# A change to a kernel

A Trainium2 kernel in raw Bass. Each change is traced through the code before it is run; then its result is given, and at the end why.

## The inputs

From the reference program:

~~~python
kernel_name = 'mk_macaron_d1_jaxref_r8_1d2403'
_drawn_inputs = setup_inputs
def setup_inputs(seed: int=0):
    np.random.seed(seed)
    _w = jnp.asarray
    def _L0_attn_setup():
        import jax, jax.numpy as jnp
        import numpy as np
        FP32_EPS = 1.1920929e-07
        def rms_norm(x):
            return x * jax.lax.rsqrt(jnp.mean(x * x, axis=-1, keepdims=True) + FP32_EPS)
        key = jax.random.key(seed)
        k1, k2, k3, k4 = jax.random.split(key, 4)
        n_embd, n_qkv = (128, 128)
        B, T = (4, 1024)
        def casted_init(k, out_f, in_f):
            s = 3.0 ** 0.5 * in_f ** (-0.5)
            return jax.random.uniform(k, (out_f, in_f), jnp.float32, -s, s)
        return {'x': jax.random.normal(k1, (B, T, n_embd), jnp.float32), 'w_qkv': casted_init(k2, 3 * n_qkv, n_embd), 'w_swiglu': casted_init(k3, 2 * n_embd, n_qkv), 'w_out': casted_init(k4, n_embd, n_embd)}
    _L0_attn_in = _L0_attn_setup()
    def _L0_ffn_setup():
        import jax, jax.numpy as jnp
        import numpy as np
        B, S, D, F, E, NS, K = (2, 128, 128, 512, 8, 8, 2)
        FS = F // NS
        key = jax.random.key(seed)
        ks = jax.random.split(key, 8)
        scale = 0.02
        return {'hidden_states': jax.random.normal(ks[0], (B, S, D), jnp.float32), 'gate_W': jax.random.normal(ks[1], (E, D), jnp.float32) * scale, 'w1_e': jax.random.normal(ks[2], (E, D, F), jnp.float32) * scale, 'w3_e': jax.random.normal(ks[3], (E, D, F), jnp.float32) * scale, 'w2_e': jax.random.normal(ks[4], (E, F, D), jnp.float32) * scale, 'w1_s': jax.random.normal(ks[5], (NS, D, FS), jnp.float32) * scale, 'w3_s': jax.random.normal(ks[6], (NS, D, FS), jnp.float32) * scale, 'w2_s': jax.random.normal(ks[7], (NS, FS, D), jnp.float32) * scale}
    _L0_ffn_in = _L0_ffn_setup()
    _d = {'L0_attn_x': _L0_attn_in['x'], 'L0_attn_w_qkv': _L0_attn_in['w_qkv'], 'L0_attn_w_swiglu': _L0_attn_in['w_swiglu'], 'L0_attn_w_out': _L0_attn_in['w_out'], 'L0_ffn_gate_W': _L0_ffn_in['gate_W'], 'L0_ffn_w1_e': _L0_ffn_in['w1_e'], 'L0_ffn_w3_e': _L0_ffn_in['w3_e'], 'L0_ffn_w2_e': _L0_ffn_in['w2_e'], 'L0_ffn_w1_s': _L0_ffn_in['w1_s'], 'L0_ffn_w3_s': _L0_ffn_in['w3_s'], 'L0_ffn_w2_s': _L0_ffn_in['w2_s']}
    _x0 = _d['L0_attn_x']
    _d['L0_attn_x'] = jax.random.normal(jax.random.fold_in(jax.random.key(seed), 1), (16, 256, 128), dtype=_x0.dtype)
    del _x0
    return _d
def setup_inputs(seed=0):
    import zlib
    import numpy as np
    out = dict(_drawn_inputs(seed))
    spreads = {}
    factors = {'L0_attn_w_qkv': 5.879,
     'L0_attn_w_swiglu': 5.195,
     'L0_attn_w_out': 5.105,
     'L0_ffn_gate_W': 8.0,
     'L0_ffn_w1_e': 8.0,
     'L0_ffn_w3_e': 8.0,
     'L0_ffn_w2_e': 8.0,
     'L0_ffn_w1_s': 8.0,
     'L0_ffn_w3_s': 8.0,
     'L0_ffn_w2_s': 8.0}
    for name, (base, spread) in spreads.items():
        noise = np.random.default_rng([zlib.crc32(name.encode()), seed]).standard_normal(out[name].shape)
        drawn = base * np.exp(spread * noise) if base else spread * noise
        out[name] = jnp.asarray(drawn.astype(out[name].dtype))
    for name, factor in factors.items():
        out[name] = (out[name] * factor).astype(out[name].dtype)
    return out
~~~

## The kernel

This version passes the check below. Parts that the changes do not touch are left out, as marked.

~~~python
import concourse.bass as bass
from concourse import mybir
from contextlib import ExitStack
P = 128
D = 128
NT = 4096
TILES = NT // P
E = 8
TOPK = 2
F = 512
FT = F // P
CH = 4
CHUNKS = TILES // CH
SEQ = 256
BATCHES = NT // SEQ
TB = SEQ // P
TILES_R = TOPK * NT // P + E
GT = 4
GROUPS = TILES_R // GT
BATCH = 4
DEEP = 4
BATCHES_P = TOPK * TILES // BATCH
# ... lines 23 to 26 left out
WPARTS = E * F // WCOLS
# ... lines 28 to 31 left out
RANK_STEP = [n + 6 for n in TAKEN]
PLAN = [{n + 10 + step: 1 + step % 2 for step in range(11)} for n in TAKEN]
# ... lines 34 to 40 stand in the diff
ACT_STAGES = [("tanh_g", 8), ("gate_results", 0), ("denominator", 6), ("copy_yT", 7), ("copy_anT", 4),
              ("weights", 5), ("squares", 4)]
PE_STAGES = [("cumulate", 6), ("transpose_y", 7), ("project", 9), ("transpose_xn", 4), ("qkv", 4),
             ("swiglu", 7)]
LN_STEPS = {}
for c in range(CHUNKS - 1):
    added = CH // TB * (c + 1) + dict(DVE_STAGES)["add_attention"]
    LN_STEPS.setdefault(max(BATCHES + max(c - 1, 0), added), []).append(c)
POOL_END = BATCHES + max(lag for _, lag in POOL_STAGES)
POOL_AHEAD = sum(len(chunks) for k, chunks in LN_STEPS.items() if k < POOL_END)
LN_AHEAD = sum(len(chunks) for chunks in LN_STEPS.values())
# ... lines 52 to 58 left out
class Step:
    def __init__(self, r, u, unroll, first):
        self.r, self.u, self.unroll, self.first = r, u, unroll, first
        self.i = r * unroll + u
    @classmethod
    def of(cls, i, unroll):
        return cls(i // unroll, i % unroll, unroll, i)
    def past(self, n):
        return self.first >= n or not isinstance(self.r, int)
    def over(self, n):
        return self.r * (self.unroll // n) + self.u // n
def pipelined(eng, stages, count, unroll, guard=2, at=None, straight=False):
    deepest = max(d for _, d in stages)
    head = count if straight else -(-(deepest + guard) // unroll) * unroll
    def static(k):
        if at and k in at:
            at[k]()
        for stage, d in stages:
            i = k - d
            if 0 <= i < count:
                stage(Step.of(i, unroll))
    for k in range(min(head, count)):
        static(k)
    if count > head:
        with eng.Fori(0, (count - head) // unroll) as r:
            for u in range(unroll):
                for stage, d in stages:
                    k = head + u - d
                    stage(Step(r + k // unroll, k % unroll, unroll, k))
    for k in range(count, count + deepest):
        static(k)
# ... lines 90 to 96 left out
def macaron(nc, x, w_qkvT, w_swigluT, w_outT, gateT, w1_e, w3_e, w2_e, w1_s, w3_s, w2_s, out):
    ctx = ExitStack()
    with ctx:
# ... lines 100 to 106 left out
        results = nc.dram_tensor("results", [(TOPK * TILES + TILES_R) * P, D], fp32, kind="Internal").ap()
        def overlaid(*groups):
            handles = {}
            for group in groups[:-1]:
                with ExitStack() as lent:
                    for name, shape, dt in group:
                        handles[name] = lent.enter_context(nc.sbuf_tensor(name, shape, dt))
            for name, shape, dt in groups[-1]:
                handles[name] = sb(name, shape, dt)
# ... lines 116 to 123 stand in the diff
        W13S, W13SL = memory["W13S"], memory["W13SL"]
        W2S = sb("W2S", [P, FT, D])
# ... lines 126 to 132 left out
        before = sb("before", [P, P], bf16)
        ones16 = sb("ones16", [P, P], bf16)
        rev_e = sb("rev_e", [P, E])
# ... lines 136 to 161 left out
        gates = sb("gates", [P, TOPK, TILES])
# ... lines 163 to 175 left out
        memory = overlaid(
            [("xTH", [P, 2, GT, P], fp32r), ("xTL", [P, 2, GT, P], fp32r)],
            [(name, [P, TILES, E], fp32) for name in ("logit", "prob", "cand", "onehot0", "onehot1")] +
            [(name, [P, E, TILES], fp32) for name in ("tot", "cum", "excl", "pick", "need")] +
            [("tile_cmp", [P, TILES_R, E], fp32)])
# ... lines 181 to 192 left out
        memory = overlaid(
            [("rows", [P, 2, GT, D], fp32),
             ("hr", [P, 2, F], fp32),
             ("hT", [P, 2, FT, P], fp32),
             ("yout", [P, 2, GT, D], fp32)],
            [("XN", [P, TILES, D], fp32)])
        rows = memory["rows"]
        hr = memory["hr"]
# ... lines 201 to 203 left out
        memory = overlaid(
            [("Y", [P, 4, TOPK, TB, D], fp32)],
            [("hs", [P, 2, FT, CH * P], fp32),
             ("silu", [P, 2, F], fp32),
             ("at_place", [P, DEEP, BATCH, P], bf16),
             ("in_tile", [P, 2, BATCH, TILES_R], bf16),
             ("pair", [P, DEEP, BATCH, 2, TILES_R], bf16)])
        Y = memory["Y"]
        hs = memory["hs"]
# ... lines 213 to 216 left out
        memory = overlaid(
            [("xn", [P, 2, TB, D], fp32),
# ... lines 219 to 225 left out
             ("ya", [P, 2, TB, D], fp32),
             ("yT", [P, 2, TB * P], fp32),
# ... lines 228 to 234 stand in the diff
        anT = memory["anT"]
        sq = memory["sq"]
# ... lines 237 to 244 left out
        ag = memory["ag"]
        ha = memory["ha"]
# ... lines 247 to 253 stand in the diff
        psT = ps("psT", [P, 512])
        psY = ps("psY", [P, 512])
# ... lines 256 to 288 left out
        g_full = sem("g_full")
        u_full = sem("u_full")
        silu_done = sem("silu_done")
        h_done = sem("h_done")
        sh_full = sem("sh_full")
        sh_added = sem("sh_added")
# ... lines 295 to 305 left out
        y_in = [sem(f"y_in{p}") for p in range(4)]
        yf_in = [sem(f"yf_in{c}") for c in range(CHUNKS)]
        y_scaled = sem("y_scaled")
        add_link = sem("add_link")
        last_link = sem("last_link")
        last_link_pool = sem("last_link_pool")
        last_added = sem("last_added")
        last_added_pool = sem("last_added_pool")
        routed_added = sem("routed_added")
        half_added = sem("half_added")
        out_sent = sem("out_sent")
# ... lines 317 to 343 left out
        psQKV = [psG, psH]
        last_y = [psY, psT]
# ... lines 346 to 353 stand in the diff
                return
            with eng.register() as wanted:
# ... lines 356 to 359 left out
        out_v = out.rearrange("(i p) d -> p i d", p=P)
        tokens_v = tokens.rearrange("(i p) d -> p i d", p=P)
        results_v = results[0:TOPK * NT, :].rearrange("(k i p) d -> p k i d", k=TOPK, p=P)
        @block.sync
        def _(sp):
            for c in range(CHUNKS):
                sp.dma_start(X[:, c * CH:(c + 1) * CH, :], x_v[:, c * CH:(c + 1) * CH, :]).then_inc(x_in[c], 16)
                if c == 1:
                    for dst, src in ((GATE[:, :], gateT), (W13S[:, 0, :], w1_s), (W13S[:, 1, :], w3_s),
                                     (W2S[:, :, :], w2_s.rearrange("(j p) d -> p j d", p=P))):
                        sp.dma_start(dst, src).then_inc(small_in, 16)
            for dst, src in ((W13[:, 0, :], w1_e), (W13[:, 1, :], w3_e), (W2[:, :], w2_e)):
                sp.dma_start(dst, src).then_inc(experts_in, 16)
            for dst, src in ((WQKV[:, :], w_qkvT), (WSW[:, :], w_swigluT), (WOUT[:, :], w_outT)):
                sp.dma_start(dst, src).then_inc(attn_in, 16)
            for l in range(2):
                def keep_tokens(s):
                    sp.wait_ge(xn_done, s.i + (l * CHUNKS + 1))
                    chunk = bass.ds(s.i * CH, CH)
                    sp.dma_start(tokens_v[:, chunk, :], XN[:, chunk, :]).then_inc(tokens_out, 16)
                pipelined(sp, [(keep_tokens, 0)], CHUNKS, 2)
                for p in range(2):
                    sp.wait_ge(y_sent[p], 16 * TILES_R // 2 * (l + 1))
                if l == 1:
                    for c in range(CHUNKS):
# ... lines 385 to 398 stand in the diff
            pool.memset(ones[:, :], 1.0).then_inc(consts, 1)
            pool.memset(ones16[:, :], 1.0).then_inc(consts, 1)
# ... lines 401 to 406 left out
            pool.affine_select(out=ident[:, :], in_=ident[:, :], compare_op=ALU.not_equal, fill=1.0,
                               base=0, pattern=[[-1, P]], channel_multiplier=1).then_inc(consts, 1)
            pool.affine_select(out=upto[:, :], in_=upto[:, :], compare_op=ALU.is_ge, fill=0.0,
                               base=0, pattern=[[1, P]], channel_multiplier=-1).then_inc(consts, 1)
            pool.affine_select(out=before[:, :], in_=before[:, :], compare_op=ALU.is_gt, fill=0.0,
                               base=0, pattern=[[1, P]], channel_multiplier=-1).then_inc(consts, 1)
# ... lines 413 to 420 left out
            pool.iota(tile_starts[:, :], pattern=[[P, TILES]], base=0, channel_multiplier=0,
                      allow_small_or_imprecise_dtypes=True).then_inc(consts, 1)
            pool.iota(tile_no[:, :], pattern=[[1, TILES_R]], base=0, channel_multiplier=0,
                      allow_small_or_imprecise_dtypes=True).then_inc(consts, 1)
            pool.wait_ge(consts, CONSTS)
            def scale_ln(l, s):
                pool.wait_ge(ln_stat, s.i + (l * CHUNKS + 1))
                pool.tensor_tensor(ln_rstd[:, s.u, :], ln_var[:, s.u, :], minus_half[:, 0:CH], ALU.pow)\
                    .then_inc(ln_scaled, 1)
            def add_routed(s):
# ... lines 431 to 436 stand in the diff
                pool.tensor_tensor(xs, xs, Y[:, s.u % 4, 1, :, :], ALU.add).then_inc(routed_added, 1)
            for l in range(2):
                def low_xnT(s):
                    wait_apart(pool, xnT_high, s.i + (l * CHUNKS + 1))
                    chunk = bass.ds(s.i * CH * P, CH * P)
                    pool.tensor_tensor(XNTL[:, chunk], XNT[:, chunk], XNTH[:, chunk].bitcast(fp32), ALU.subtract)\
# ... lines 443 to 454 left out
                if l == 0:
                    pool.wait_ge(experts_in, 48)
                    for j in range(2 * WPARTS):
                        w, cols = j % 2, bass.ds(j // 2 * WCOLS, WCOLS)
                        pool.tensor_copy(W13H[:, w, cols], W13[:, w, cols]).then_inc(w_high, 1)
# ... lines 460 to 473 left out
                def send_results(s):
# ... lines 475 to 477 left out
                    else:
                        pool.wait_ge(y_sent[s.u], 16 * GT * (GROUPS // 2 * (l + 1) - 1))
                    for t in range(GT):
                        tile = s.i * GT + t
                        if last and t < GT - 1:
                            pool.wait_ge(y_part, (GT - 1) * l + t + 1)
# ... lines 484 to 493 left out
                def mean_square(s):
# ... lines 495 to 504 left out
                    pool.tensor_tensor(at_eps[:, u, :, :], at_ms[:, u, 2, :].unsqueeze(1).to_broadcast([P, 2, TB]),
                                       rms_eps[:, :, :], ALU.mult).then_inc(rms_terms, 1)
                def residual(s):
                    wait_apart(pool, xn_ready, s.i + 1)
                    xs = X[:, bass.ds(s.i * TB, TB), :]
                    pool.tensor_tensor(xs, xs, xn[:, s.u % 2, :, :], ALU.add).then_inc(xres_done, 1)
                def qkv_rsqrt(s):
# ... lines 512 to 516 left out
                    pool.tensor_tensor(ms[:, 0:2, :], qk_ss[:, s.u % 2, :, :], at_eps[:, s.u % 2, :, :], ALU.add)\
# ... lines 518 to 521 left out
                if l == 0:
                    stages = {"qkv_rsqrt": qkv_rsqrt, "add_routed": add_routed, "residual": residual,
                              "at_rsqrt": at_rsqrt, "mean_square": mean_square}
                    def scale_ahead(chunks):
                        def run():
# ... lines 527 to 535 stand in the diff
                ys, xs = YF[:, :, chunk, :], X[:, chunk, :]
                link.then(pool.tensor_tensor(ys, ys, gates[:, :, chunk].unsqueeze(3).to_broadcast([P, TOPK, CH, D]),
                                             ALU.mult))
                link.then(pool.tensor_tensor(xs, xs, ys[:, 0, :, :], ALU.add))
                pool.tensor_tensor(xs, xs, ys[:, 1, :, :], ALU.add).then_inc(last_added_pool, 1)
        @block.vector
        def _(dve):
# ... lines 543 to 548 left out
            def stats(l, s):
                if l == 0:
                    dve.wait_ge(x_in[s.i], 16)
                else:
                    dve.wait_ge(at_added, CH // TB * (s.i + 1))
                base = 2 * CHUNKS * l
# ... lines 555 to 557 left out
                dve.wait_ge(ln_link, base + 2 * s.i + 1)
                for t in range(CH):
                    i = dve.bn_aggr(ln_mv[:, s.u % 2, t, :], ln_stats[:, s.u % 2, t, :])
                i.then_inc(ln_link, 1)
                dve.wait_ge(ln_link, base + 2 * s.i + 2)
                dve.tensor_scalar(ln_var[:, s.u % 2, :], ln_mv[:, s.u % 2, :, 1], LN_EPS, None, ALU.add)\
                   .then_inc(ln_stat, 1)
            def normalise(l, s):
                dve.wait_ge(ln_scaled, s.i + (l * CHUNKS + 1))
                for t in range(CH):
                    i = dve.tensor_scalar(XN[:, s.i * CH + t, :], X[:, s.i * CH + t, :],
                                          ln_mv[:, s.u % 2, t, 0:1], ln_rstd[:, s.u % 2, t:t + 1],
# ... lines 570 to 583 stand in the diff
                    dve.scalar_tensor_tensor(xs, psH[:, c % 2, :], 0.25 / NS, xs, ALU.mult, ALU.add)\
                       .then_inc(sh_added, 1)
                done = [0]
# ... lines 587 to 595 stand in the diff
                        stats(l, Step.of(c, 2))
                    if 0 < c <= CHUNKS and (l == 0 or c >= LN_AHEAD):
                        normalise(l, Step.of(c - 1, 2))
# ... lines 599 to 667 left out
                def batch(b):
                    at = slice(b * BATCH, (b + 1) * BATCH)
# ... lines 670 to 674 left out
                    dve.tensor_tensor(in_tile[:, b % 2, :, :], column[:, 0:TILES_R].unsqueeze(1).to_broadcast(cmp3),
                                      wide(pos_part[:, 1, at], cmp3), ALU.is_equal).then_inc(tile_made, 1)
# ... lines 677 to 680 left out
                def experts():
# ... lines 682 to 687 left out
                    dve.tensor_scalar(w_off[:, :], tile_e[:, :], float(E - 1), float(F),
                                      ALU.min, ALU.mult).then_inc(w_off_done, 1)
                def table():
# ... lines 691 to 702 left out
                    dve.tensor_tensor(source[:, :], found[:, :], spare[:, :], ALU.add).then_inc(table_done, 1)
                slots_of()
                taken = 0
                for k in range(SHARED):
# ... lines 707 to 711 left out
                    if k == TABLE_STEP[l]:
                        table()
# ... lines 714 to 720 stand in the diff
                    g, par = s.over(GT), s.u // GT
                    dve.wait_ge(xT_psum, g + (GROUPS * l + 1))
# ... lines 723 to 728 left out
                def copy_y_last(par, t):
                    dve.wait_ge(y_psum, TILES_R * (l + 1) - GT + t + 1)
                    if t == 0:
                        dve.wait_ge(y_sent[par], 16 * GT * (GROUPS // 2 * (l + 1) - 1))
                    return dve.tensor_copy(yout[:, par, t, :], last_y[t % 2][:, t * D:(t + 1) * D])
                def copy_y(s):
                    if isinstance(s.i, int) and TILES_R - GT <= s.i < TILES_R - 1:
                        copy_y_last(s.u // GT, s.u % GT).then_inc(y_part, 1)
                    if s.u % GT != GT - 1:
                        return
                    g, par = s.over(GT), s.u // GT
                    if isinstance(s.i, int) and s.i == TILES_R - 1:
                        copy_y_last(par, GT - 1).then_inc(y_done, 1)
                        return
                    dve.wait_ge(y_psum, s.i + (TILES_R * l + 1))
# ... lines 744 to 755 stand in the diff
                        i = dve.bn_stats(at_stats[:, s.u, t, :],
                                         X[:, bass.ds(s.i * TB + t, 1), :].rearrange("p a d -> p (a d)"))
                    i.then_inc(at_link, 1)
                def at_aggregate(s):
                    wait_apart(dve, at_link, s.i * 2 + 1)
                    if s.past(2):
# ... lines 762 to 790 left out
                def scale_q(s):
                    dve.wait_ge(y_link, s.i * 2 + 1)
                    dve.scalar_tensor_tensor(ysc[:, s.u, :, :], tq[:, s.u, :, :], 1.0, rec[:, s.u, :, :],
                                             ALU.add, ALU.mult).then_inc(y_link, 1)
# ... lines 795 to 801 left out
                def gate_g(s):
                    dve.wait_ge(tg_done, s.i + 1)
                    dve.scalar_tensor_tensor(ag[:, s.u, :], tg[:, s.u, :], 1.0, psU[:, 1, 256:512],
                                             ALU.add, ALU.mult).then_inc(h_link, 1)
# ... lines 806 to 811 left out
                def add_attention(s):
                    dve.wait_ge(at_psum, s.i + 1)
                    dve.wait_ge(xres_done, s.i + 1)
                    xs = X[:, bass.ds(s.i * TB, TB), :].rearrange("p t d -> p (t d)")
                    dve.scalar_tensor_tensor(xs, psY[:, 0:TB * D], 0.5, xs, ALU.mult, ALU.add)\
                       .then_inc(at_added, 1)
                stages = {"weigh_v": weigh_v, "gate_u": gate_u, "add_attention": add_attention,
                          "at_normalise": at_normalise, "at_statistics": at_statistics, "attend": attend,
                          "at_aggregate": at_aggregate, "invert": invert, "scale_q": scale_q, "gate_g": gate_g}
                def ln_ahead(chunks):
                    def run():
                        for c in chunks:
                            stats(1, Step.of(c, 2))
# ... lines 825 to 847 stand in the diff
            for l in range(2):
                def copy_xnT(s):
                    act.wait_ge(xnT_psum, s.i + (CHUNKS * l + 1))
                    act.activation(XNT[:, bass.ds(s.i * CH * P, CH * P)], psH[:, s.u, :], ACT.Copy)\
                       .then_inc(xnT_done, 1)
                def copy_logits(s):
                    act.wait_ge(logits_done, s.i + (CHUNKS * l + 1))
                    act.activation(logit[:, bass.ds(s.i * CH, CH), :],
                                   psY[:, :].rearrange("p (t e) -> p t e", t=CH)[:, :, 0:E], ACT.Copy)\
                       .then_inc(logits_out, 1)
                def high_xnT(s):
                    act.wait_ge(logits_done, s.i + (CHUNKS * l + 1))
                    chunk = bass.ds(s.i * CH * P, CH * P)
                    act.activation(XNTH[:, chunk], XNT[:, chunk], ACT.Copy).then_inc(xnT_high, 1)
# ... lines 862 to 874 stand in the diff
                        act.wait_ge(batch_used, BATCHES_P * l + b - DEEP + 1)
                    act.activation(pair[:, b % DEEP, :, 0, :], in_tile[:, b % 2, :, :], ACT.Copy,
# ... lines 877 to 882 left out
                for c in range(CHUNKS + 2):
                    if c < CHUNKS:
                        copy_xnT(Step.of(c, 2))
                    if 1 <= c <= CHUNKS:
                        copy_logits(Step.of(c - 1, 2))
                    if c >= 2:
                        high_xnT(Step.of(c - 2, 2))
                    for _ in range(EARLY[l].get(c, 0)):
                        silu_shared(taken)
                        taken += 1
                act.wait_ge(shifted, l + 1)
# ... lines 894 to 900 stand in the diff
                def copy_hT(s):
                    act.wait_ge(hT_psum, s.i + (TILES_R * l + 1))
                    act.activation(hT[:, s.u % 2, :, :].rearrange("p j c -> p (j c)"), psH[:, s.u % 2, :],
                                   ACT.Copy).then_inc(hT_done, 1)
                def silu_routed(s):
                    act.wait_ge(g_full, s.i + (first_routed[l] + 1))
                    if s.i < 2:
# ... lines 908 to 924 stand in the diff
                    for k in range(TOPK):
                        for t in range(TB):
                            ys = Y[:, s.u % 4, k, t, :]
                            i = act.activation(ys, ys, ACT.Copy, scale=gates[:, k, bass.ds(s.i * TB + t, 1)])
                    i.then_inc(y_scaled, 1)
                def copy_anT(s):
                    act.wait_ge(anT_psum, s.i + 1)
                    if s.past(2):
# ... lines 933 to 961 left out
                def copy_yT(s):
                    act.wait_ge(yT_psum, s.i + 1)
                    if s.past(2):
                        act.wait_ge(uv_psum, s.i - 1)
                    act.activation(yT[:, s.u % 2, :], psT[:, TB * P:2 * TB * P], ACT.Copy).then_inc(yT_done, 1)
                def tanh_g(s):
                    act.wait_ge(uv_psum, s.i + 1)
# ... lines 969 to 975 stand in the diff
            pe.wait_ge(small_in, 64)
            def product(out, a_high, a_low, b_high, b_low):
# ... lines 978 to 981 left out
            def table_entry(l, s):
                key = (l, s.first, isinstance(s.r, int))
                if key not in entries:
                    entries[key] = pe.value_load(w_off[0:1, bass.ds(s.i, 1)], min_val=0, max_val=(E - 1) * F)
                return entries[key]
            for l in range(2):
                def in_shared(s):
                    f = s.u % FT
                    if l == 0 and s.i == 0:
                        pe.wait_ge(ws_split, 1)
                    if f == 0:
# ... lines 993 to 1004 stand in the diff
                if l == 1:
                    pe.wait_ge(at_added, BATCHES)
                for c in range(CHUNKS + 1):
                    if c < CHUNKS:
# ... lines 1009 to 1011 left out
                        for t in range(CH):
                            i = pe.transpose(psH[:, c % 2, t * P:(t + 1) * P], XN[:, c * CH + t, :], ident[:, :])
                        i.then_inc(xnT_psum, 1)
                    if c > 0:
# ... lines 1016 to 1018 left out
                        for t in range(CH):
                            tok = ((c - 1) * CH + t) * P
# ... lines 1021 to 1023 left out
                    for _ in range(EARLY[l].get(c, 0)):
                        in_shared(Step.of(taken, 2 * FT))
                        taken += 1
                def out_shared(s):
# ... lines 1028 to 1034 stand in the diff
                        for f in range(FT):
                            i = pe.matmul(psH[:, par, t * D:(t + 1) * D], hs[:, par, f, t * P:(t + 1) * P],
                                          W2S[:, f, :], start=(f == 0), stop=(f == FT - 1))
                    i.then_inc(sh_full, 1)
                def rank():
                    pe.wait_ge(picked, l + 1)
                    flat = chosen16[:, :, :].rearrange("p i e -> p (i e)")
                    pe.matmul(psY[:, 0:TILES * E], before[:, :], flat, start=True, stop=True)
                    pe.matmul(psY[:, TILES * E:2 * TILES * E], ones16[:, :], flat, start=True, stop=True)\
                      .then_inc(ranked, 1)
                def batch(b):
                    pe.wait_ge(place_made, BATCHES_P * l + b + 1)
                    pe.wait_ge(pair_made, BATCHES_P * l + b + 1)
                    for m in range(BATCH):
                        i = pe.matmul(psT[:, 0:2 * TILES_R], at_place[:, b % DEEP, m, :],
# ... lines 1050 to 1052 left out
                batches = 0
                for k in range(taken, SHARED + 1):
# ... lines 1055 to 1065 stand in the diff
                pe.wait_ge(w_split, 2 * WPARTS)
                pe.wait_ge(ranks_read, l + 1)
                def transpose_rows(s):
                    if s.u % GT:
                        return
                    g, par = s.over(GT), s.u // GT
                    pe.wait_ge(rows_in[par], 16 * GT * (s.over(2 * GT) + (l * GROUPS // 2 + 1)))
                    for t in range(GT):
                        i = pe.transpose(psT[:, t * P:(t + 1) * P], rows[:, par, t, :], ident[:, :])
                    i.then_inc(xT_psum, 1)
                def in_routed(s):
# ... lines 1077 to 1079 left out
                    if s.u % GT == 0:
                        pe.wait_ge(xT_done, s.over(GT) + (GROUPS * l + 1))
                    if s.i < 2:
                        pe.wait_ge(silu_done, s.i + (first_routed[l] - 1))
                    product(psG[:, s.u % 2, :], high, low, W13H[:, 0, cols], W13L[:, 0, cols]).then_inc(g_full, 1)
                    if s.i < 2:
                        pe.wait_ge(h_done, s.i + (first_routed[l] - 1))
                    product(psU[:, s.u % 2, :], high, low, W13H[:, 1, cols], W13L[:, 1, cols]).then_inc(u_full, 1)
                def transpose_h(s):
                    pe.wait_ge(h_done, s.i + (first_routed[l] + 1))
# ... lines 1090 to 1093 left out
                def out_routed(s):
                    at = table_entry(l, s)
                    pe.wait_ge(hT_done, s.i + (TILES_R * l + 1))
                    if s.u % GT == 0 and s.past(GT):
                        pe.wait_ge(y_done, s.over(GT) + GROUPS * l)
                    t = s.u % GT
                    into = psY
                    if isinstance(s.i, int) and s.i >= TILES_R - GT:
                        into = last_y[t % 2]
                        if t >= 2:
                            pe.wait_ge(y_part, (GT - 1) * l + t - 1)
                    for f in range(FT):
# ... lines 1106 to 1115 stand in the diff
                        pe.lower_ap(W13H[:, half, bass.ds(at, F)])
                        pe.lower_ap(W13L[:, half, bass.ds(at, F)])
# ... lines 1118 to 1124 stand in the diff
                order = [n for n, _ in PE_STAGES]
                lag = dict(PE_STAGES)
                apart = lag["transpose_y"] - lag["transpose_xn"]
                y_first = order.index("transpose_y") < order.index("transpose_xn")
                def transpose_xn(s):
# ... lines 1130 to 1133 left out
                    if s.past(1):
# ... lines 1135 to 1174 left out
                def project(s):
                    pe.wait_ge(ha_done, s.i + 1)
                    if s.past(1):
                        pe.wait_ge(at_added, s.i)
                    for t in range(TB):
                        i = pe.matmul(psY[:, t * D:(t + 1) * D], ha[:, s.u, t * P:(t + 1) * P], WOUT[:, :],
                                      start=True, stop=True)
# ... lines 1182 to 1188 stand in the diff
    import numpy as np
    import concourse.bacc as bacc
# ... lines 1191 to 1195 left out
    gateT[:, :E] = np.asarray(L0_ffn_gate_W).T
# ... lines 1197 to 1216 left out
~~~

## The check

Each version is built for the chip and then run in the instruction-level simulator with its race detector on. The run must end, and the outputs must be finite and agree with the reference within bounds. A version can fail by a data race, a semaphore race, a deadlock, NaN or inf, wrong values, a read of memory that it has not written, or a refusal by the build. The simulator fills memory that was never written with NaN and refuses most reads of bytes that still belong to an earlier tile.

## Change 1, to the kernel above

~~~diff
--- before.py
+++ after.py
@@ -34,7 +34,10 @@
 PLAN_LAG = 3
 TABLE_STEP = [n + 23 for n in TAKEN]
 EXPERTS_STEP = [n + 25 for n in TAKEN]
-POOL_CHUNKS = (1, 4)
+FRONT = [7, 5]
+POOL_CHUNKS = (0, 2, 4)
+DVE_CHUNKS = tuple(c for c in range(CHUNKS) if c not in POOL_CHUNKS)
+HALF_STEP = 24
 POOL_STAGES = [("qkv_rsqrt", 5), ("residual", 5), ("at_rsqrt", 3), ("mean_square", 4), ("add_routed", 1)]
 DVE_STAGES = [("at_normalise", 4), ("at_aggregate", 3), ("gate_g", 8), ("at_statistics", 2), ("gate_u", 8),
               ("invert", 6), ("scale_q", 6), ("weigh_v", 5), ("attend", 6), ("add_attention", 9)]
@@ -116,8 +119,9 @@
             return handles
         X = sb("X", [P, TILES, D])
         W13H = sb("W13H", [P, 2, E * F], fp32r)
-        memory = overlaid([("W13", [P, 2, E * F], fp32)], [("W13L", [P, 2, E * F], fp32r)])
-        W13, W13L = memory["W13"], memory["W13L"]
+        memory = overlaid([("W13", [P, 2, E * F], fp32)], [("YF", [P, TOPK, TILES, D], fp32)],
+                          [("W13L", [P, 2, E * F], fp32r)])
+        W13, W13L, YF = memory["W13"], memory["W13L"], memory["YF"]
         W2 = sb("W2", [P, E * FT * D])
         W13SH = sb("W13SH", [P, 2, F], fp32r)
         memory = overlaid([("W13S", [P, 2, F], fp32)], [("W13SL", [P, 2, F], fp32r)])
@@ -228,7 +232,6 @@
              ("tg", [P, 2, TB * P], fp32),
              ("ag", [P, 2, TB * P], fp32),
              ("ha", [P, 2, TB * P], fp32)],
-            [("YF", [P, TOPK, TILES, D], fp32)],
             [("XNT", [P, NT], fp32)],
             [("XNTL", [P, NT], fp32r), ("XNTH", [P, NT], fp32r)])
         xn = memory["xn"]
@@ -247,7 +250,6 @@
         XNTH = memory["XNTH"]
         XNTL = memory["XNTL"]
         XNT = memory["XNT"]
-        YF = memory["YF"]
         psG = ps("psG", [P, 2, 512])
         psU = ps("psU", [P, 2, 512])
         psH = ps("psH", [P, 2, 512])
@@ -346,8 +348,10 @@
         block = ctx.enter_context(nc.Block())
         CONSTS = 13
         SHARED = CHUNKS * FT
-        first_shared = [l * (SHARED + TILES_R) for l in range(2)]
-        first_routed = [f + SHARED for f in first_shared]
+        front = [chunks * FT for chunks in FRONT]
+        def shared_at(l, k):
+            return l * (SHARED + TILES_R) + (k if k < front[l] else TILES_R + k)
+        first_routed = [l * (SHARED + TILES_R) + front[l] for l in range(2)]
         def wait_apart(eng, semaphore, value):
             if isinstance(value, int):
                 eng.wait_ge(semaphore, value)
@@ -385,14 +389,25 @@
                         chunk = slice(c * CH, (c + 1) * CH)
                         for k in range(TOPK):
                             sp.dma_start(YF[:, k, chunk, :], results_v[:, k, chunk, :]).then_inc(yf_in[c], 16)
+                    by_pool, by_dve = 0, 0
+                    for c in range(CHUNKS):
+                        if c in POOL_CHUNKS:
+                            by_pool += 1
+                            sp.wait_ge(last_added_pool, by_pool)
+                        else:
+                            by_dve += 1
+                            sp.wait_ge(last_added, by_dve)
+                        chunk = slice(c * CH, (c + 1) * CH)
+                        sp.dma_start(out_v[:, chunk, :], X[:, chunk, :]).then_inc(out_sent, 16)
+                    sp.wait_ge(out_sent, 16 * CHUNKS)
                     continue
                 def load_results(s):
                     if s.past(4):
                         sp.wait_ge(routed_added, s.i - 3)
                     for k in range(TOPK):
-                        sp.dma_start(Y[:, s.u, k, :, :], results_v[:, k, bass.ds(s.i * TB, TB), :])\
-                          .then_inc(y_in[s.u], 16)
-                pipelined(sp, [(load_results, 0)], BATCHES, 4)
+                        sp.dma_start(Y[:, s.u % 4, k, :, :], results_v[:, k, bass.ds(s.i * TB, TB), :])\
+                          .then_inc(y_in[s.u % 4], 16)
+                pipelined(sp, [(load_results, 0)], BATCHES, 4, straight=True)
         @block.gpsimd
         def _(pool):
             one = Chain(pool, const_link)
@@ -431,6 +446,8 @@
                 xs = X[:, bass.ds(s.i * TB, TB), :]
                 wait_apart(pool, y_scaled, s.i + 1)
                 if s.first == 0:
+                    pool.wait_ge(sh_added, FRONT[0])
+                if s.first == FRONT[0] * CH // TB:
                     pool.wait_ge(sh_added, CHUNKS)
                 pool.tensor_tensor(xs, xs, Y[:, s.u % 4, 0, :, :], ALU.add).then_inc(add_link, 1)
                 wait_apart(pool, add_link, s.i + 1)
@@ -527,9 +544,10 @@
                             for c in chunks:
                                 scale_ln(1, Step.of(c, 2))
                         return run
-                    pipelined(pool, [(stages[n], d) for n, d in POOL_STAGES], BATCHES, 4,
+                    pipelined(pool, [(stages[n], d) for n, d in POOL_STAGES], BATCHES, 4, straight=True,
                               at={k: scale_ahead(chunks) for k, chunks in LN_STEPS.items() if k < POOL_END})
             link = Chain(pool, last_link_pool)
+            pool.wait_ge(sh_added, CHUNKS + FRONT[1])
             for c in POOL_CHUNKS:
                 pool.wait_ge(yf_in[c], 16 * TOPK)
                 chunk = slice(c * CH, (c + 1) * CH)
@@ -570,14 +588,14 @@
                                           ALU.subtract, ALU.mult)
                 i.then_inc(xn_done, 1)
             for l in range(2):
-                def gated(hidden, s, base):
-                    dve.wait_ge(silu_done, s.i + (base + 1))
-                    dve.wait_ge(u_full, s.i + (base + 1))
+                def gated(hidden, s, turn):
+                    dve.wait_ge(silu_done, turn + 1)
+                    dve.wait_ge(u_full, turn + 1)
                     dve.tensor_tensor(hidden, silu[:, s.u % 2, :], psU[:, s.u % 2, :], ALU.mult).then_inc(h_done, 1)
                 def gated_shared(s):
                     if s.past(2 * FT) and s.u % FT == 0:
                         dve.wait_ge(sh_full, s.over(FT) + (CHUNKS * l - 1))
-                    gated(hs[:, s.u // FT, s.u % FT, :], s, first_shared[l])
+                    gated(hs[:, s.u // FT, s.u % FT, :], s, shared_at(l, s.i))
                 def add_shared(c):
                     dve.wait_ge(sh_full, c + (CHUNKS * l + 1))
                     xs = X[:, c * CH:(c + 1) * CH, :].rearrange("p t d -> p (t d)")
@@ -587,9 +605,10 @@
                 def shared_steps(n):
                     for _ in range(n):
                         k = done[0]
-                        gated_shared(Step.of(k, 2 * FT))
                         done[0] += 1
-                        if k >= 6 and k % FT == 6 % FT:
+                        if k < front[l]:
+                            gated_shared(Step.of(k, 2 * FT))
+                        if k >= 6 and k % FT == 6 % FT and k // FT <= FRONT[l]:
                             add_shared(k // FT - 1)
                 for c in range(CHUNKS + 1 + EARLY_LAG):
                     if c < CHUNKS and (l == 0 or c >= LN_AHEAD):
@@ -714,7 +733,7 @@
                     if k == EXPERTS_STEP[l]:
                         experts()
                 def gated_routed(s):
-                    gated(hr[:, s.u % 2, :], s, first_routed[l])
+                    gated(hr[:, s.u % 2, :], s, s.i + first_routed[l])
                 def copy_xT(s):
                     if s.u % GT:
                         return
@@ -744,12 +763,37 @@
                     if s.past(2 * GT):
                         dve.wait_ge(y_sent[par], 16 * GT * (s.over(2 * GT) + l * GROUPS // 2))
                     dve.tensor_copy(yout[:, par, :, :].rearrange("p t d -> p (t d)"), psY[:, :]).then_inc(y_done, 1)
-                def add_shared_last():
+                pipelined(dve, [(gated_routed, 2), (copy_y, 4), (copy_xT, 0)], TILES_R, 2 * GT,
+                          straight=True)
+                if l == 1:
+                    halves = [(c, k) for c in DVE_CHUNKS for k in range(TOPK)]
+                    added = [0]
+                    def add_half():
+                        c, k = halves[added[0]]
+                        if k == 0:
+                            dve.wait_ge(yf_in[c], 16 * TOPK)
+                        elif k > 0:
+                            dve.wait_ge(last_link, added[0])
+                        if k == TOPK - 1 and c >= FRONT[1]:
+                            dve.wait_ge(sh_added, CHUNKS + c + 1)
+                        added[0] += 1
+                        for t in range(c * CH, (c + 1) * CH):
+                            i = dve.scalar_tensor_tensor(X[:, t, :], YF[:, k, t, :], gates[:, k, t:t + 1], X[:, t, :],
+                                                         ALU.mult, ALU.add)
+                        i.then_inc(last_link if k < TOPK - 1 else last_added, 1)
+                    for k in range(front[1], SHARED):
+                        gated_shared(Step.of(k, 2 * FT))
+                        if k % FT == 6 % FT and k // FT > FRONT[1]:
+                            add_shared(k // FT - 1)
+                        if k >= HALF_STEP:
+                            add_half()
+                    add_half()
                     add_shared(CHUNKS - 1)
-                pipelined(dve, [(gated_routed, 2), (copy_y, 4), (copy_xT, 0)], TILES_R, 2 * GT,
-                          at={1: add_shared_last}, straight=True)
-                if l == 1:
+                    add_half()
                     continue
+                for k in range(front[0], SHARED):
+                    gated_shared(Step.of(k, 2 * FT))
+                add_shared(CHUNKS - 1)
                 def at_statistics(s):
                     dve.wait_ge(routed_added, s.i + 1)
                     for t in range(TB):
@@ -825,23 +869,8 @@
                             if c > 0:
                                 normalise(1, Step.of(c - 1, 2))
                     return run
-                pipelined(dve, [(stages[n], d) for n, d in DVE_STAGES], BATCHES, 2,
+                pipelined(dve, [(stages[n], d) for n, d in DVE_STAGES], BATCHES, 2, straight=True,
                           at={k: ln_ahead(chunks) for k, chunks in LN_STEPS.items()})
-            dve.wait_ge(sh_added, 2 * CHUNKS)
-            n = 0
-            for c in range(CHUNKS):
-                if c in POOL_CHUNKS:
-                    continue
-                dve.wait_ge(yf_in[c], 16 * TOPK)
-                n += 1
-                for k in range(TOPK):
-                    for t in range(c * CH, (c + 1) * CH):
-                        i = dve.scalar_tensor_tensor(X[:, t, :], YF[:, k, t, :], gates[:, k, t:t + 1], X[:, t, :],
-                                                     ALU.mult, ALU.add)
-                    if k == 0:
-                        i.then_inc(last_link, 1)
-                        dve.wait_ge(last_link, n)
-                i.then_inc(last_added, 1)
         @block.scalar
         def _(act):
             act.wait_ge(consts, CONSTS)
@@ -862,13 +891,13 @@
                 if l == 0:
                     act.wait_ge(small_in, 64)
                     act.activation(W13SH[:, :, :], W13S[:, :, :], ACT.Copy).then_inc(ws_high, 1)
-                def silu_of(s, base):
-                    act.wait_ge(g_full, s.i + (base + 1))
-                    if s.first + base >= 2:
-                        act.wait_ge(h_done, s.i + (base - 1))
+                def silu_of(s, turn):
+                    act.wait_ge(g_full, turn + 1)
+                    if turn >= 2:
+                        act.wait_ge(h_done, turn - 1)
                     act.activation(silu[:, s.u % 2, :], psG[:, s.u % 2, :], ACT.Silu).then_inc(silu_done, 1)
                 def silu_shared(k):
-                    silu_of(Step.of(k, 2), first_shared[l])
+                    silu_of(Step.of(k, 2), shared_at(l, k))
                 def pairs(b):
                     act.wait_ge(tile_made, BATCHES_P * l + b + 1)
                     if b >= DEEP:
@@ -894,7 +923,8 @@
                 act.activation(prob[:, :, :], cand[:, :, :], ACT.Exp).then_inc(expd, 1)
                 batches = 0
                 for k in range(taken, SHARED):
-                    silu_shared(k)
+                    if k < front[l]:
+                        silu_shared(k)
                     for _ in range(PLAN[l].get(k, 0)):
                         pairs(batches)
                         batches += 1
@@ -908,17 +938,9 @@
                         act.wait_ge(h_done, s.i + (first_routed[l] - 1))
                     act.activation(silu[:, s.u % 2, :], psG[:, s.u % 2, :], ACT.Silu).then_inc(silu_done, 1)
                 pipelined(act, [(silu_routed, 0), (copy_hT, 1)], TILES_R, 2, straight=True)
+                for k in range(front[l], SHARED):
+                    silu_shared(k)
                 if l == 1:
-                    by_pool = 0
-                    for c in range(CHUNKS):
-                        if c in POOL_CHUNKS:
-                            by_pool += 1
-                            act.wait_ge(last_added_pool, by_pool)
-                        else:
-                            act.wait_ge(last_added, c + 1 - by_pool)
-                        chunk = slice(c * CH, (c + 1) * CH)
-                        act.dma_start(out_v[:, chunk, :], X[:, chunk, :]).then_inc(out_sent, 16)
-                    act.wait_ge(out_sent, 16 * CHUNKS)
                     continue
                 def gate_results(s):
                     act.wait_ge(y_in[s.u % 4], 16 * TOPK * (s.over(4) + 1))
@@ -969,7 +991,7 @@
                     act.activation(tg[:, s.u % 2, :], psU[:, 1, 256:512], ACT.Tanh, scale=0.5).then_inc(tg_done, 1)
                 stages = {"copy_yT": copy_yT, "tanh_g": tanh_g, "weights": weights, "copy_anT": copy_anT,
                           "squares": squares, "denominator": denominator, "gate_results": gate_results}
-                pipelined(act, [(stages[n], d) for n, d in ACT_STAGES], BATCHES, 4)
+                pipelined(act, [(stages[n], d) for n, d in ACT_STAGES], BATCHES, 4, straight=True)
         @block.tensor
         def _(pe):
             pe.wait_ge(consts, CONSTS)
@@ -993,12 +1015,13 @@
                         pe.wait_ge(xnT_split, s.over(FT) + (CHUNKS * l + 1))
                     chunk = bass.ds(s.over(FT) * CH * P, CH * P)
                     tile = slice(f * P, (f + 1) * P)
-                    if s.past(2):
-                        pe.wait_ge(silu_done, s.i + (first_shared[l] - 1))
+                    turn = shared_at(l, s.i)
+                    if s.past(2):
+                        pe.wait_ge(silu_done, turn - 1)
                     product(psG[:, s.u % 2, :], W13SH[:, 0, tile], W13SL[:, 0, tile], XNTH[:, chunk], XNTL[:, chunk])\
                         .then_inc(g_full, 1)
                     if s.past(2):
-                        pe.wait_ge(h_done, s.i + (first_shared[l] - 1))
+                        pe.wait_ge(h_done, turn - 1)
                     product(psU[:, s.u % 2, :], W13SH[:, 1, tile], W13SL[:, 1, tile], XNTH[:, chunk], XNTL[:, chunk])\
                         .then_inc(u_full, 1)
                 taken = 0
@@ -1028,7 +1051,7 @@
                     if s.u % FT:
                         return
                     c, par = s.over(FT), s.u // FT
-                    pe.wait_ge(h_done, s.i + (first_shared[l] + FT))
+                    pe.wait_ge(h_done, shared_at(l, s.i) + FT)
                     if s.past(2 * FT):
                         pe.wait_ge(sh_added, c + (CHUNKS * l - 1))
                     for t in range(CH):
@@ -1055,11 +1078,11 @@
                     for _ in range(PLAN[l].get(k - PLAN_LAG, 0)):
                         batch(batches)
                         batches += 1
-                    if k < SHARED:
+                    if k < front[l]:
                         in_shared(Step.of(k, 2 * FT))
                     if k == RANK_STEP[l]:
                         rank()
-                    if 5 <= k < SHARED + 1:
+                    if 5 <= k < front[l] + 5:
                         out_shared(Step.of(k - 5, 2 * FT))
                 pe.wait_ge(w_off_done, l + 1)
                 pe.wait_ge(experts_in, 48)
@@ -1106,10 +1129,8 @@
                         i = pe.matmul(into[:, t * D:(t + 1) * D], hT[:, s.u % 2, f, :],
                                       W2[:, bass.ds(at + f * D, D)], start=(f == 0), stop=(f == FT - 1))
                     i.then_inc(y_psum, 1)
-                def out_last():
-                    out_shared(Step.of(SHARED - FT, 2 * FT))
                 def last_read():
-                    pe.wait_ge(sh_added, CHUNKS * (l + 1))
+                    pe.wait_ge(sh_added, CHUNKS * l + FRONT[l])
                 def look_up(s):
                     at = table_entry(l, s)
                     for half in range(2):
@@ -1118,7 +1139,12 @@
                     for f in range(FT):
                         pe.lower_ap(W2[:, bass.ds(at + f * D, D)])
                 pipelined(pe, [(in_routed, 2), (look_up, 1), (transpose_h, 3), (out_routed, 4), (transpose_rows, 0)],
-                          TILES_R, 2 * GT, at={1: out_last, 3: last_read}, straight=True)
+                          TILES_R, 2 * GT, at={3: last_read}, straight=True)
+                for k in range(front[l], SHARED + 2):
+                    if k < SHARED:
+                        in_shared(Step.of(k, 2 * FT))
+                    if k >= front[l] + 5:
+                        out_shared(Step.of(k - 5, 2 * FT))
                 if l == 1:
                     continue
                 pe.wait_ge(attn_in, 48)
@@ -1182,7 +1208,7 @@
                     i.then_inc(at_psum, 1)
                 stages = {"project": project, "transpose_y": transpose_y, "swiglu": swiglu, "cumulate": cumulate,
                           "transpose_xn": transpose_xn, "qkv": qkv}
-                pipelined(pe, [(stages[n], d) for n, d in PE_STAGES], BATCHES, 2)
+                pipelined(pe, [(stages[n], d) for n, d in PE_STAGES], BATCHES, 2, straight=True)
 _INS = ["x", "w_qkvT", "w_swigluT", "w_outT", "gateT", "w1_e", "w3_e", "w2_e", "w1_s", "w3_s", "w2_s"]
 def kernel(L0_attn_x, L0_attn_w_qkv, L0_attn_w_swiglu, L0_attn_w_out, L0_ffn_gate_W, L0_ffn_w1_e,
            L0_ffn_w3_e, L0_ffn_w2_e, L0_ffn_w1_s, L0_ffn_w3_s, L0_ffn_w2_s):
~~~

### Trace

1. Hunks in order.
- Constants: FRONT=[7,5], POOL_CHUNKS=(0,2,4), so DVE_CHUNKS=(1,3,5,6,7); HALF_STEP=24.
- YF leaves the attention/XNT overlay and joins the W13/W13L overlay.
- `front`, `shared_at` and `first_routed` renumber the turns of psG, psU, g_full, u_full, silu_done and h_done.
- sync: output stores move here from the ACT queue; `load_results` becomes straight, on Y and y_in.
- Pool: `add_routed` waits sh_added 7, then 8 at batch 14; straight pipeline; the last adds wait sh_added CHUNKS+5.
- DVE: `gated` takes a turn; `shared_steps` stops at front; `add_half` works on X, YF, gates, last_link and last_added; the old final loop goes.
- ACT: late `silu_shared` after the routed tiles; stores removed.
- PE: late `in_shared` and `out_shared`; `out_last` goes; `last_read` waits for fewer additions.

2. Turn numbers. CHUNKS=8, FT=4, SHARED=32, TILES_R=72, so front=[28,20]. In layer 0, shared k=0..27 take turns 0..27, routed tiles take 28..99, and k=28..31 take 100..103. In layer 1, k=0..19 take 104..123, routed 124..195, and k=20..31 take 196..207. Both starts of the routed phase are even, so the parity `s.u % 2` alternates without a break. ACT, DVE and PE issue these turns in the same order.

3. PE at a late step: k=28 in layer 0 has turn 100 and `pe.wait_ge(silu_done, turn - 1)` asks for 99. Turn 98 is then finished, the last user of psG slot 0. The h_done wait does the same for psU. The banks are free.

4. Late out_shared. Layer 0 runs k=28..33, and k=33 gives `out_shared(28)`, chunk 7, psH half 1. Half 1 last held hT of tile 71, and `out_routed` already waited hT_done for that tile. In layer 1, k=25, 29 and 33 give chunks 5, 6 and 7. For chunk 5 the wait is shared_at(1,20)+4=200, which is turn 199, k=23. `in_shared` at k=25 needs only turn 199 as well. For chunk 6, sh_added must reach 6+7=13, and five early additions of layer 1 supply that. No cycle here.

5. Does Y overwrite a live hs? Y holds 4*2*2*128*4 = 8192 bytes per partition; hs is 16384, with half 0 the first 8192. Both groups start at the same place if allocation is a stack. Layer 0's one late chunk is 7, which is odd and uses half 1. Chunk 6's reads are closed by `last_read`, sh_added 7, before the results that precede the load. Layer 1 uses no Y.

6. Does YF overwrite a live W13L? YF is 2*32*128*4 = 32768 bytes and W13L is 2*4096*4 = 32768. W13L is read by in_routed only, and the YF loads follow both y_sent waits of layer 1, after every routed result has left. XNTH, which the late chunks still read, no longer shares with YF. In layer 0, attention's DVE writes come after `add_shared(CHUNKS - 1)`, whose sh_full follows the last XNTH read.

7. Counts of sh_added. Early steps add chunk k//4-1 at k=6,10,..., with k//FT <= FRONT. Layer 0's last is k=30, chunk 6: seven. Layer 1's last is k=22, chunk 4: five, total 13. Pool's wait for 8+5=13 is met. Late layer 1 adds chunk 5 at k=26, chunk 6 at k=30 and chunk 7 afterwards. Layer 0's batch 14 covers tiles 28 and 29, the start of chunk 7, and waits for 8.

8. `add_half`, walked by hand. `halves` has 5*2=10 entries: 0:(1,0), 1:(1,1), 2:(3,0), 3:(3,1), 4:(5,0), and so on. Calls occur at k=24..31, which is eight, plus two more: ten. The lines are `elif k > 0: dve.wait_ge(last_link, added[0])`, then `added[0] += 1`, then `i.then_inc(last_link if k < TOPK - 1 else last_added, 1)`. Is the awaited count reachable?
- Entry 0, k=24: waits yf_in[1], then last_link=1.
- Entry 1, k=25: waits last_link >= 1, met; raises last_added to 1, last_link stays 1.
- Entry 2, k=26: waits yf_in[3]; last_link=2.
- Entry 3, k=27: waits last_link >= 3, with last_link at 2.

9. Could another increment raise last_link to 3? The second halves raise last_added. The next first half is entry 4, behind entry 3 on DVE's own in-order stream. Pool's `Chain` uses `last_link_pool`. The removed block waited `last_link, n` with n from 1 and one increment per chunk, so an earlier increment elsewhere would have spoiled that protection; none is printed. The removed counter n counted chunks, and the new `added[0]` counts halves; they agree only at the first chunk. DVE therefore stays at entry 3 for ever. PE then stops for want of h_done, and sync waits for last_added 2 before chunk 3's store.

10. Another doubt: entry 4, (5,0), reads X chunk 5, which add_shared(5) wrote at k=26. Its only wait is yf_in[5]; the sh_added wait belongs to k=1. Under the Trainium skill's VectorE page, program order on DVE does not make a read after a write safe. gated_shared(28) between them waits sh_full 14 and u_full, neither of which follows sh_added 14, as PE's own wait for 14 sits at k=33. This would be an unordered access, but it lies after entry 3 and is never issued.

11. The new output stores on sync: the wait order is chunk 0 by Pool, 1 by DVE, 2 by Pool, 3 by DVE, with counts 1,1,2,2. They match the producers, so only the stalled count holds them. The straight pipelines keep the same slots (`s.u % 4` for Y with unroll 4), and add nothing before the stall.

12. Weighing: the self-wait at entry 3 is certain on every schedule and comes before the missing order at entry 4. No earlier fault appeared in layer 0 or the routed phase of layer 1. The forecast is a hang: Vector waits for last_link 3 while only 2 can be reached.

Verdict before the run: it deadlocks (chance of passing: 3 in 100).

### Result

The version deadlocked.

~~~text
DeadlockException: Deadlock detected!
simulate(): machine quiescent with 28 timeline(s) still parked — deadlock:
  core 0 I-15721: parked on SemWait { wait: SyncWait { sync_type: semaphore, id: 143, ant_name: Some("h_done"), wait_mode: sem_ge_imm, wait_value: Some(205), wait_reg: None }, receive_overhead_ns: 29 }
  core 0 I-15764: parked on SemWait { wait: SyncWait { sync_type: semaphore, id: 96, ant_name: Some("barrier_Pool_Activation_PE_DVE_SP_gather"), wait_mode: sem_ge_imm, wait_value: Some(4), wait_reg: None }, receive_overhead_ns: 8 }
  core 0 I-237: parked on SemWait { wait: SyncWait { sync_type: semaphore, id: 175, ant_name: Some("last_added"), wait_mode: sem_ge_imm, wait_value: Some(2), wait_reg: None }, receive_overhead_ns: 0 }
  core 0 I-3782: parked on SemWait { wait: SyncWait { sync_type: semaphore, id: 173, ant_name: Some("last_link"), wait_mode: sem_ge_imm, wait_value: Some(3), wait_reg: None }, receive_overhead_ns: 7 }
[cut]
~~~

## Trying a fix

Steps 8 and 9 found it: `last_link` parked at 3 is entry 3's wait on `added[0]`; `last_added` 2 and `h_done` 205 follow; the message is cut. First halves must be counted. Step 10's missing `sh_added` order also hits chunk 6; chunk 7's `add_shared` lacks its `last_link` wait.

~~~diff
--- before.py
+++ after.py
@@ -774,6 +774,6 @@
                             dve.wait_ge(yf_in[c], 16 * TOPK)
                         elif k > 0:
-                            dve.wait_ge(last_link, added[0])
-                        if k == TOPK - 1 and c >= FRONT[1]:
+                            dve.wait_ge(last_link, added[0] // TOPK + 1)
+                        if c >= FRONT[1] and (k == TOPK - 1 or c < CHUNKS - 1):
                             dve.wait_ge(sh_added, CHUNKS + c + 1)
                         added[0] += 1
@@ -789,4 +789,5 @@
                             add_half()
                     add_half()
+                    dve.wait_ge(last_link, len(DVE_CHUNKS))
                     add_shared(CHUNKS - 1)
                     add_half()
~~~

Entries 1, 3, 5, 7 and 9 now wait for `last_link` 1 to 5, each raised by the half before. Chunks 5 and 6 wait for `sh_added` 14 and 15 after `add_shared` at k=26 and k=30. Chunk 7 adds its first half, waits for `last_link` 5, then adds the shared part and waits for 16. No wait precedes its own producer. The remaining risk is a race that the hang hid, perhaps in left-out lines; a pass is likely. Chance of passing: 84 in 100.

The patched version passed the check.

The pass confirms that the hang is gone. No run shows that the `sh_added` waits or the wait before `add_shared(CHUNKS - 1)` were needed, as all went in together, and the patched version was not run on a chip. The patch cures the fault and keeps the whole change. The try was wrong to find an order missing at chunk 5: once entry 3's `last_link` wait can be met, it follows entry 2, which DVE issues after `add_shared(5)`, so entry 4's `sh_added` wait adds no order there.

## Why change 1 failed

The rule comes from the code: a wait must not need an increment that the same engine issues after it. Before the change `n += 1` ran once per chunk, like the increment, so `dve.wait_ge(last_link, n)` was met, and `dve.wait_ge(sh_added, 2 * CHUNKS)` stood before every half. A chip would hang too, since every increment of `last_link` still to come stands behind the wait on the same engine.

The trace in hindsight. The forecast was right, and for the true cause. Steps 8 and 9 decided it. The message confirms the waits for `last_link` 3 and `last_added` 2, and a stop for `h_done` 205, though it does not name the engine: by the code PE and ACT both ask for 205 at turn 206.

Step 10's conclusion is false, and step 12 repeats it. Between `add_shared(5)` and entry 4 it names only `gated_shared(28)`, though entry 2's increment of `last_link` and entry 3's wait on it also stand there. Entry 4 can be issued only after that wait, and entry 2's increment covers the earlier DVE instructions, just as one `i.then_inc` covers the four instructions of a half. It missed two cases that have no such wait between the accesses: at k=30 `add_shared(6)` is followed at once by entry 6, (6,0), which waits only for `yf_in[6]`; and `add_shared(CHUNKS - 1)` follows entry 8, (7,0), on the same part of X with a wait for `sh_full` only.

Neither of these two places was reached in the failing version, as the deadlock comes first. The patched version has waits at both, so its pass does not show whether the check would have reported them.

Step 5 rested on an assumed stack allocation, and step 9 on no unseen increment of `last_link`.

To carry over. When a change alters what a loop counts, recount every wait value against the increments that can come before it: here an index over all halves is not the number of halves that raise that semaphore.
